# Value projection spread over all eight PSUM banks, with the source-score column moved from the Vector to the Scalar engine

A Trainium2 kernel in raw Bass, reviewed for correctness before it was run.

## The reference

~~~python
import numpy as np
import jax
import jax.numpy as jnp
def _softmax(x, axis=-1):
    return jax.nn.softmax(x, axis=axis)
def _gelu(x):
    return jax.nn.gelu(x, approximate=True)
def _silu(x):
    return jax.nn.silu(x)
def _sigmoid(x):
    return jax.nn.sigmoid(x)
def _layernorm(x, axis=-1, eps=1e-05):
    m = jnp.mean(x, axis=axis, keepdims=True)
    v = jnp.var(x, axis=axis, keepdims=True)
    return (x - m) / jnp.sqrt(v + eps)
def _scatter_add(tgt, idx, src, axis=0):
    return tgt.at[idx].add(src)
def _segment_sum(src, seg, n):
    return jax.ops.segment_sum(src, seg, n)
kernel_name = 'mk_adj_ffn_d1_adj_r2_4898e6'
def setup_inputs(seed: int=0):
    np.random.seed(seed)
    _w = jnp.asarray
    def _rec_inputs():
        import jax
        import jax.numpy as jnp
        _gk = jax.random.key(seed)
        x = -0.0002928 + 1 * jax.random.normal(jax.random.fold_in(_gk, 1), (2048, 256), jnp.float32)
        _a = jax.random.bernoulli(jax.random.fold_in(_gk, 2), 0.000976562, (2048, 2048))
        _a = jnp.logical_or(_a, jnp.swapaxes(_a, -1, -2))
        _a = jnp.logical_or(_a, jnp.eye(2048, dtype=bool))
        _af = _a.astype(jnp.float32)
        adj = _af
        return (x, adj)
    x, adj = _rec_inputs()
    def _L0_gnn_setup():
        import jax, jax.numpy as jnp
        import numpy as np
        IN_C, HID_C = (256, 256)
        ALPHA = 0.2
        N = 4096
        NEG_BIG = -9000000000000000.0
        key = jax.random.key(seed)
        k1, k2, k3, k4, k5, k6, k7 = jax.random.split(key, 7)
        h = jax.random.normal(k1, (N, IN_C), dtype=jnp.float32)
        adj = jax.random.randint(k2, (N, N), 0, 2).astype(jnp.float32)
        gain = np.sqrt(2.0 / (1.0 + ALPHA ** 2))
        lim_W = gain * np.sqrt(6.0 / (2 * IN_C + HID_C))
        W = jax.random.uniform(k3, (2 * IN_C, HID_C), jnp.float32, -lim_W, lim_W)
        lim_a = np.sqrt(1.0 / HID_C)
        a_w = jax.random.uniform(k4, (HID_C,), jnp.float32, -lim_a, lim_a)
        a_b = jax.random.uniform(k5, (), jnp.float32, -lim_a, lim_a)
        lim_fc = np.sqrt(1.0 / IN_C)
        fc_w = jax.random.uniform(k6, (IN_C, HID_C), jnp.float32, -lim_fc, lim_fc)
        fc_b = jax.random.uniform(k7, (HID_C,), jnp.float32, -lim_fc, lim_fc)
        return {'h': h, 'adj': adj, 'W': W, 'a_w': a_w, 'a_b': a_b, 'fc_w': fc_w, 'fc_b': fc_b}
    _L0_gnn_all = _L0_gnn_setup()
    _L0_gnn_in = {k: v for k, v in _L0_gnn_all.items() if k in ('W', 'a_w', 'a_b', 'fc_w', 'fc_b')}
    del _L0_gnn_all
    def _L0_ffn_setup():
        import jax, jax.numpy as jnp
        import numpy as np
        B, T, D, FF, E = (4, 1024, 256, 1024, 8)
        TOP_K = 2
        EPS = 0.01
        key = jax.random.key(seed)
        ks = jax.random.split(key, 7)
        s = 0.02
        return {'x': jax.random.normal(ks[0], (B, T, D), dtype=jnp.float32), 'Wg': jax.random.normal(ks[1], (D, E), dtype=jnp.float32) * s, 'bg': jnp.zeros((E,), dtype=jnp.float32), 'W1': jax.random.normal(ks[2], (E, D, FF), dtype=jnp.float32) * s, 'b1': jnp.zeros((E, FF), dtype=jnp.float32), 'W2': jax.random.normal(ks[3], (E, FF, D), dtype=jnp.float32) * s, 'b2': jnp.zeros((E, D), dtype=jnp.float32)}
    _L0_ffn_all = _L0_ffn_setup()
    _L0_ffn_in = {k: v for k, v in _L0_ffn_all.items() if k in ('Wg', 'bg', 'W1', 'b1', 'W2', 'b2')}
    del _L0_ffn_all
    return {'x': x, 'adj': adj, 'L0_gnn_W': _L0_gnn_in['W'], 'L0_gnn_a_w': _L0_gnn_in['a_w'], 'L0_gnn_a_b': _L0_gnn_in['a_b'], 'L0_gnn_fc_w': _L0_gnn_in['fc_w'], 'L0_gnn_fc_b': _L0_gnn_in['fc_b'], 'L0_ffn_Wg': _L0_ffn_in['Wg'], 'L0_ffn_bg': _L0_ffn_in['bg'], 'L0_ffn_W1': _L0_ffn_in['W1'], 'L0_ffn_b1': _L0_ffn_in['b1'], 'L0_ffn_W2': _L0_ffn_in['W2'], 'L0_ffn_b2': _L0_ffn_in['b2']}
def reference(x, adj, L0_gnn_W, L0_gnn_a_w, L0_gnn_a_b, L0_gnn_fc_w, L0_gnn_fc_b, L0_ffn_Wg, L0_ffn_bg, L0_ffn_W1, L0_ffn_b1, L0_ffn_W2, L0_ffn_b2):
    import jax
    import jax.numpy as jnp
    def _L0_gnn_ref(h, adj, W, a_w, a_b, fc_w, fc_b):
        import jax, jax.numpy as jnp
        import numpy as np
        IN_C, HID_C = (256, 256)
        ALPHA = 0.2
        N = 4096
        NEG_BIG = -9000000000000000.0
        Wh1 = h @ W[:IN_C]
        Wh2 = h @ W[IN_C:]
        s1 = Wh1 @ a_w
        s2 = Wh2 @ a_w
        e = s1[:, None] + s2[None, :] + a_b
        e = jnp.where(e >= 0, e, ALPHA * e)
        e = jnp.where(adj > 0, e, NEG_BIG)
        att = jax.nn.softmax(e, axis=1)
        return att @ (h @ fc_w + fc_b)
    def _L0_ffn_ref(x, Wg, bg, W1, b1, W2, b2):
        import jax, jax.numpy as jnp
        import numpy as np
        B, T, D, FF, E = (4, 1024, 256, 1024, 8)
        TOP_K = 2
        EPS = 0.01
        b, t, d = x.shape
        e = Wg.shape[1]
        logits = jnp.einsum('btd,de->bte', x, Wg) + bg
        gates = jax.nn.softmax(logits, axis=-1)
        vals, idx = jax.lax.top_k(gates, TOP_K)
        vals = vals / (jnp.sum(vals, axis=-1, keepdims=True) + EPS)
        w = jnp.sum(jax.nn.one_hot(idx, e, dtype=x.dtype) * vals[..., None], axis=-2)
        w = w.reshape(-1, e)
        xf = x.reshape(-1, d)
        h = jax.nn.relu(jnp.einsum('nd,edf->enf', xf, W1) + b1[:, None, :])
        y = jnp.einsum('enf,efd->end', h, W2) + b2[:, None, :]
        out = jnp.einsum('ne,end->nd', w, y)
        return out.reshape(b, t, d)
    x = x + _L0_gnn_ref(_layernorm(x, axis=-1), adj, L0_gnn_W, L0_gnn_a_w, L0_gnn_a_b, L0_gnn_fc_w, L0_gnn_fc_b)
    x = x + _L0_ffn_ref(_layernorm(x, axis=-1)[None], L0_ffn_Wg, L0_ffn_bg, L0_ffn_W1, L0_ffn_b1, L0_ffn_W2, L0_ffn_b2)[0]
    return x
_drawn_inputs = setup_inputs
def setup_inputs(seed=0):
    import zlib
    import numpy as np
    out = dict(_drawn_inputs(seed))
    spreads = {'L0_ffn_bg': (0.0, 0.1), 'L0_ffn_b1': (0.0, 0.268), 'L0_ffn_b2': (0.0, 0.1)}
    factors = {}
    for name, (base, spread) in spreads.items():
        noise = np.random.default_rng([zlib.crc32(name.encode()), seed]).standard_normal(out[name].shape)
        drawn = base * np.exp(spread * noise) if base else spread * noise
        out[name] = jnp.asarray(drawn.astype(out[name].dtype))
    for name, factor in factors.items():
        out[name] = (out[name] * factor).astype(out[name].dtype)
    return out
~~~

## The kernel before

This version passed the check below.

Parts that the change does not touch are left out, as marked.

~~~python
from contextlib import ExitStack
import concourse.bass as bass
from concourse import mybir
F32 = mybir.dt.float32
F32R = mybir.dt.float32r
I32 = mybir.dt.int32
ALU = mybir.AluOpType
ACT = mybir.ActivationFunctionType
AXIS = mybir.AxisListType.X
P = 128
SLOPE = 0.2
MASKED = -9000000000000000.0
LN_EPS = 1e-05
GATE_EPS = 0.01
FAR_BELOW = -1.0e30
BANK = 512
def graph_attention_experts(nc, x, adj, gnn_w, a_w, a_b, fc_w, fc_b, gate_w, gate_b, w1, b1, w2, b2, out):
    N, D = x.shape
    E, _, FF = w1.shape
    T = N // P
    DB = D // P
    FB = FF // P
    QUADS = N // BANK
    JQ = BANK // P
    TOPK = 2
    PAIRS = TOPK * N
    TILE = 2 * P
    SLOTS = (PAIRS - E) // P + E
    HALF = E - 1
    FULL = (SLOTS - HALF) // 2
    TILES = FULL + HALF
    TE = T * E
    NO_TOKEN = 2.0 * N
    HBANKS = FB // 2
    B2K = 32 + E
    FCK = 33
    DX = D + 2
    EARLY_ROWS, LATE_ROWS = slice(0, T - 2), slice(T - 2, T)
    HOTS = 4
    WARM_START, WARM_SPLIT, WARM_NORM, WARM_CHOICE, WARM_RANK, WARM_GATHER = 42, 4, 6, 17, 28, 24
    CONSTS = 11
    assert D == 256 and N == 2048 and FB == 8 and TE == P and SLOTS == 2 * FULL + HALF
    ctx = ExitStack()
    with ctx:
        def sb(name, shape, dt=F32):
            return ctx.enter_context(nc.sbuf_tensor(name, shape, dt))
        def sem(name):
            return ctx.enter_context(nc.semaphore(name))
# ... lines 49 to 61 left out
        stats = sb("stats", [P, T, 6])
        moments = sb("moments", [P, T, 2])
        spread = sb("spread", [P, T])
        rstd = sb("rstd", [P, T])
        newton = sb("newton", [P, T])
        centre = sb("centre", [P, T])
        s1_pos = sb("s1_pos", [P, T])
        z_max = sb("z_max", [P, 2])
        relu_max = sb("relu_max", [P, 2])
        e_max = sb("e_max", [P, 2])
        neg_max = sb("neg_max", [P, 2])
        half_sums = sb("half_sums", [P, T, 2])
        row_sum = sb("row_sum", [P, T])
        row_rcp = sb("row_rcp", [P, T])
        ab_col = sb("ab_col", [P, 1])
        gate_ws = sb("gate_ws", [P, DB, E])
        gate_bs = sb("gate_bs", [P, E])
        b1_cols = sb("b1_cols", [P, E * FB])
        b2_parts = sb("b2_parts", [B2K, D], F32R)
        row_expert = sb("row_expert", [P, 1])
        b2_choice = sb("b2_choice", [B2K, TILES])
        b2_select = sb("b2_select", [B2K, P], F32R)
        tile_expert = sb("tile_expert", [1, TILES], I32)
        gather_idx = sb("gather_idx", [P, SLOTS], I32)
        add_idx = sb("add_idx", [P, SLOTS], I32)
        slot_weight = sb("slot_weight", [P, SLOTS])
        gather_now = sb("gather_now", [P, 2, 2], I32)
        add_now = sb("add_now", [P, 2, 2], I32)
        base = (nc.sbuf_base + 31) // 32 * 32
        def at(name, offset, shape, dt=F32):
            return nc.alloc_sbuf_tensor_at(name, shape, dt, offset=base + offset)
        K = 1024
        w1_sb = at("w1_sb", 0, [P, E, DB, FF])
        LOW = E * DB * FF * 4
        w2_sb = at("w2_sb", LOW, [P, E, FB, D])
        A = LOW + E * FB * D * 4
        B, C, X, Z = A + 16 * K, A + 32 * K, A + 48 * K, A + 64 * K
        v_hi = at("v_hi", LOW, [P, T, D], F32R)
        v_lo = at("v_lo", LOW + 16 * K, [P, T, D], F32R)
        s2_rows = at("s2_rows", LOW + 32 * K, [P, N])
        adj_sb = at("adj_sb", LOW + 40 * K, [P, 2, N])
# ... lines 103 to 184 left out
        w2_lo = at("w2_lo", A + 8 * K, [P, FB, D], F32R)
        h_hi = at("h_hi", B, [P, FB, TILE], F32R)
        h_lo = at("h_lo", B + 8 * K, [P, FB, TILE], F32R)
        w1_hi = at("w1_hi", C, [P, DB, FF], F32R)
        w1_lo = at("w1_lo", C + 8 * K, [P, DB, FF], F32R)
        last_hi = at("last_hi", C, [P, FB, D], F32R)
        last_lo = at("last_lo", C + 8 * K, [P, FB, D], F32R)
        w1_full = at("w1_full", C, [P, DB, FF])
        xt_hi = at("xt_hi", X, [P, 2, DB, TILE], F32R)
        xt_lo = at("xt_lo", X + 4 * K, [P, 2, DB, TILE], F32R)
        xt_full = at("xt_full", X, [P, 2, DB, TILE])
        h_full = at("h_full", X + 8 * K, [P, 2, BANK])
        y_sb = at("y_sb", X + 12 * K, [P, 2, 2, D])
        x_rows = at("x_rows", Z, [P, 2, 2, D])
        bank = [ctx.enter_context(nc.psum_tensor(f"bank{i}", [P, BANK], F32)) for i in range(8)]
        turn_bank, attn_bank, wide_bank, value_bank = bank[0:4], bank[4:6], bank[6:8], bank[4:8]
        early_bank = bank[0:6]
        h_bank, y_bank, xt_bank = bank[0:4], bank[4:6], bank[6:8]
        xn2_dram = nc.dram_tensor("xn2_dram", [N, D], F32).ap()
        x_in = [sem(f"x_in{g}") for g in range(4)]; small_in = sem("small_in"); late_in = sem("late_in")
        adj_in = [sem("adj_in0"), sem("adj_in1")]
        w1_in = sem("w1_in"); w2_in = sem("w2_in"); xn2_out = sem("xn2_out"); out_init = sem("out_init")
        rows_in = [sem("rows_in0"), sem("rows_in1")]; added = sem("added")
        consts = sem("consts"); pool_step = sem("pool_step")
        proj_step = sem("proj_step"); c_ready = sem("c_ready")
        ln_var = sem("ln_var"); ln_std = sem("ln_std"); ln_step = sem("ln_step"); ln_done = sem("ln_done"); xn_odd = sem("xn_odd"); xn_even = sem("xn_even"); centre_ready = sem("centre_ready")
        xt_turned = sem("xt_turned"); xt_even = sem("xt_even"); xt_odd = sem("xt_odd")
        xn_t_rounded = sem("xn_t_rounded"); xn_t_ready = sem("xn_t_ready")
        fc_rounded = sem("fc_rounded"); c2_rounded = sem("c2_rounded"); fc_ready = sem("fc_ready"); c2_ready = sem("c2_ready")
        s2_psum = sem("s2_psum"); s2_ready = sem("s2_ready")
        bias_zero = sem("bias_zero"); bias_hi = sem("bias_hi"); bias_ready = sem("bias_ready")
        v_psum = sem("v_psum"); v_hi_ready = sem("v_hi_ready"); v_ready = sem("v_ready")
        b1_turned = sem("b1_turned"); b1_ready = sem("b1_ready")
        s1_ready = sem("s1_ready"); preloaded = sem("preloaded")
        mask_ready = sem("mask_ready"); z_ready = sem("z_ready"); relu_ready = sem("relu_ready")
        e_max_ready = sem("e_max_ready"); e_ready = sem("e_ready"); probs_ready = sem("probs_ready"); sum_ready = sem("sum_ready")
        turned = sem("turned"); pt_hi_ready = sem("pt_hi_ready"); pt_lo_ready = sem("pt_lo_ready")
        attn_psum = sem("attn_psum"); rcp_ready = sem("rcp_ready"); x1_ready = sem("x1_ready")
        logits_psum = sem("logits_psum"); gate_psum = sem("gate_psum"); gate_ready = sem("gate_ready"); route = sem("route"); exp_ready = sem("exp_ready")
        logits_shifted = sem("logits_shifted"); weights_ready = sem("weights_ready")
        chosen_ready = sem("chosen_ready"); totals_psum = sem("totals_psum"); totals_ready = sem("totals_ready")
        position_psum = sem("position_psum"); slots_hot = sem("slots_hot"); rows_hot = sem("rows_hot"); pos_ready = sem("pos_ready"); vals_ready = sem("vals_ready"); slots_psum = sem("slots_psum"); slots_ready = sem("slots_ready"); slots_turned = sem("slots_turned")
        neg_max_ready = sem("neg_max_ready"); b2_zero = sem("b2_zero"); b2_hi = sem("b2_hi"); b2_lo = sem("b2_lo")
        b2_selected = sem("b2_selected"); routed_b1 = sem("routed_b1")
        tables = sem("tables"); experts_known = sem("experts_known"); one_rows = sem("one_rows")
        pool_passed = sem("pool_passed")
        gather_cols = sem("gather_cols"); add_cols = sem("add_cols")
        xt_psum = sem("xt_psum"); x_hi_ready = sem("x_hi_ready"); x_lo_ready = sem("x_lo_ready")
        w1_hi_ready = sem("w1_hi_ready"); w1_lo_ready = sem("w1_lo_ready")
        w2_hi_ready = sem("w2_hi_ready"); w2_lo_ready = sem("w2_lo_ready")
        h_psum = sem("h_psum"); h_full_ready = sem("h_full_ready")
        h_hi_ready = sem("h_hi_ready"); h_lo_ready = sem("h_lo_ready"); h_used = sem("h_used")
        y_ready = sem("y_ready")
        adj_tiles = adj.rearrange("(t p) j -> p t j", p=P)
        x_tiles = x.rearrange("(t p) d -> p t d", p=P)
        out_tiles = out.rearrange("(t p) d -> p t d", p=P)
        xn2_tiles = xn2_dram.rearrange("(t p) d -> p t d", p=P)
        w1_view = w1.rearrange("e (b p) f -> p e b f", p=P)
        w2_view = w2.rearrange("e (b p) d -> p e b d", p=P)
        XG = 4
        SMALL = 6
        LATE = 5
        def half_tile(t):
            return isinstance(t, int) and t >= FULL
        def second_parts(t):
            return (last_hi, last_lo) if isinstance(t, int) and t == TILES - 1 else (w2_hi, w2_lo)
        def done(t, full, half):
            return full * t if not isinstance(t, int) or t <= FULL else full * FULL + half * (t - FULL)
        def per_expert(ap, n=T):
            return ap.unsqueeze(2).to_broadcast([P, n, E])
        block = ctx.enter_context(nc.Block())
        @block.sync
        def _(sp):
# ... lines 258 to 262 left out
            sp.dma_start(fc_ext[:, :, 0:D], fc_w.rearrange("(b p) f -> p b f", p=P)).then_inc(small_in, 16)
            sp.dma_start(ab_col[:, :], a_b.unsqueeze(0).to_broadcast([P, 1])).then_inc(small_in, 16)
            sp.wait_ge(bias_zero, 1)
            sp.dma_start(fcb_raw[0:1, :], fc_b.unsqueeze(0)).then_inc(small_in, 16)
# ... lines 267 to 303 left out
        def _(pool):
# ... lines 305 to 311 left out
            pool.memset(fcb_raw[:, :], 0.0).then_inc(bias_zero, 1)
            pool.memset(fc_ext[:, :, D + 1:DX], 0.0).then_inc(consts, 1)
            pool.wait_ge(pool_step, 2)
            steps[0] = 2
# ... lines 316 to 319 left out
            pool.iota(column[:, :], [[1, P]], base=0, channel_multiplier=0,
                      allow_small_or_imprecise_dtypes=True).then_inc(consts, 1)
            pool.iota(token[:, :], [[P, T]], base=1, channel_multiplier=1,
                      allow_small_or_imprecise_dtypes=True).then_inc(consts, 1)
            pool.iota(id_less[:, :], [[1, E]], base=-E, channel_multiplier=0,
                      allow_small_or_imprecise_dtypes=True).then_inc(consts, 1)
            pool.iota(block_limits[:, :], [[P, T]], base=0, channel_multiplier=0,
                      allow_small_or_imprecise_dtypes=True).then_inc(consts, 1)
            pool.iota(row_expert[:, :], [[0, 1]], base=0, channel_multiplier=1,
                      allow_small_or_imprecise_dtypes=True).then_inc(consts, 1)
            pool.memset(minus_one[:, :], -1.0).then_inc(consts, 1)
            pool.memset(cum_blocks[:, 0:1], 0.0).then_inc(consts, 1)
            pool.memset(cum_pairs[:, 0:1], 0.0).then_inc(consts, 1)
            pool.memset(b2_rows[:, :], 0.0).then_inc(b2_zero, 1)
            pool.wait_ge(consts, CONSTS)
            pool.tensor_copy(ones_r[:, :], ones[0:FCK, :]).then_inc(one_rows, 1)
            pool.wait_ge(small_in, 16 * SMALL)
            pool.wait_ge(one_rows, 1)
            pool.tensor_copy(fcb_parts[:, :], fcb_raw[:, :]).then_inc(bias_hi, 1)
            pool.wait_ge(bias_hi, 1)
            pool.tensor_tensor(fcb_parts[32:FCK, :], fcb_raw[32:FCK, :], fcb_parts[32:FCK, :].bitcast(F32),
# ... lines 341 to 381 left out
            for g in range(HOTS):
# ... lines 383 to 388 left out
                pool.tensor_tensor(slot_vals[:, ks, 1, :], in_slot[:, ks, :], top_w_pairs[:, ks, :], ALU.mult)\
                    .then_inc(vals_ready, 1)
            pool.wait_ge(tables, 1)
            pool.wait_ge(slots_psum, 1)
            def gather(t, par):
# ... lines 394 to 425 left out
            gather(1, 1)
            pool.wait_ge(tables, 3)
            step(-1, 1)
            for t in range(0, 2):
# ... lines 430 to 433 left out
            for t in range(2 * (FULL // 2 - 2), TILES + 1):
                step(t, t % 2)
        def evict_turned(eng, unit, copy, done):
            g, b = unit // DB, unit % DB
            eng.wait_ge(xt_turned, DB * QUADS + unit + 1)
            copy(xn2_t[:, b, g * BANK:(g + 1) * BANK], turn_bank[unit % 4][:, :]).then_inc(done, 1)
        @block.scalar
        def _(act):
            def copy(dst, src):
                return act.activation(dst, src, ACT.Copy)
            def square_root(n, ts):
# ... lines 445 to 450 left out
            def normalise(t, dst, done):
                act.activation(dst[:, t, :], x_sb[:, t, :], ACT.Identity, scale=rstd[:, t:t + 1],
                               bias=centre[:, t:t + 1]).then_inc(done, 1)
            def relu_row(t, par):
                act.wait_ge(z_ready, t + 1)
                act.activation(relu_max[:, par:par + 1], z_max[:, par:par + 1], ACT.Relu,
                               scale=(1 - SLOPE) / SLOPE, bias=s1_pos[:, bass.ds(t, 1)]).then_inc(relu_ready, 1)
            def relu(t, par, half):
                cols = slice(half * N // 2, (half + 1) * N // 2)
                act.activation(relu_part[:, cols], z[:, par, cols], ACT.Relu, scale=(1 - SLOPE) / SLOPE,
                               bias=s1_pos[:, bass.ds(t, 1)]).then_inc(relu_ready, 1)
            def exponent(t, par, half):
                cols = slice(half * N // 2, (half + 1) * N // 2)
# ... lines 464 to 470 left out
            def round_turned(t, q):
                act.wait_ge(turned, 4 * t + q + 1)
                copy(pt_hi[:, q, :], turn_bank[q][:, :]).then_inc(pt_hi_ready, 1)
            def attention(t, par):
                static = isinstance(t, int)
                here = not static or t >= 0
                following = not static or t + 1 < T
# ... lines 478 to 494 left out
                    round_turned(t + 1, 1)
            square_root(1, slice(0, T))
            act.wait_ge(centre_ready, 1)
            for t in range(1, T, 2):
                normalise(t, xn, xn_odd)
            for unit in range(DB * QUADS):
                act.wait_ge(xt_turned, unit + 1)
                copy(xn_t_hi[:, unit % DB, unit // DB * BANK:(unit // DB + 1) * BANK], early_bank[unit % 6][:, :])\
                    .then_inc(xn_t_rounded, 1)
            for c in range(QUADS):
                if c == 2:
                    preload(ACT.Exp, 0)
                act.wait_ge(s2_psum, c + 1)
                act.activation(s2_rows[:, c * BANK:(c + 1) * BANK], wide_bank[c % 2][:, :], ACT.Copy, scale=SLOPE)\
                    .then_inc(s2_ready, 1)
            def round_value(t):
                act.wait_ge(v_psum, t + 1)
                copy(v_hi[:, t, :], value_bank[t % 4][:, 0:D]).then_inc(v_hi_ready, 1)
            for t in range(0, 2):
                round_value(t)
            act.wait_ge(s1_ready, 1)
            relu_row(0, 0)
            relu(0, 0, 0)
            for t in range(2, 4):
                round_value(t)
            relu(0, 0, 1)
            for t in range(4, 8):
                round_value(t)
            exponent(0, 0, 0)
            act.wait_ge(s1_ready, 2)
            relu_row(1, 1)
            relu(1, 1, 0)
            for t in range(8, 10):
# ... lines 528 to 536 left out
            for t in range(14, T):
                round_value(t)
            act.wait_ge(s1_ready, T)
            for t in range(0, 2):
                attention(t, t % 2)
# ... lines 542 to 556 left out
            def gate_rows(g):
                act.wait_ge(gate_psum, g + 1)
                copy(logits_t[:, g * BANK:(g + 1) * BANK], wide_bank[g % 2][0:E, :]).then_inc(gate_ready, 1)
            for g in range(1, QUADS):
                evict_turned(act, DB * g, copy, xt_even)
# ... lines 562 to 568 left out
            act.wait_ge(totals_psum, 1)
            copy(totals[:, :], wide_bank[0][:, 0:P]).then_inc(totals_ready, 1)
            act.wait_ge(b1_turned, 1)
            copy(b1_cols[:, :], wide_bank[1][:, 0:E * FB]).then_inc(b1_ready, 1)
            act.wait_ge(experts_known, 1)
            act.wait_ge(w1_in, 16 * DB * E)
            act.wait_ge(b1_ready, 1)
            def expert_of(t):
                return act.value_load(tile_expert[0:1, bass.ds(t, 1)], min_val=0, max_val=E - 1)
            def round_w1(t, c, e):
# ... lines 579 to 583 left out
                dst = w1_full if half_tile(t) else w1_hi
                copy(dst[:, :, cols].unsqueeze(1), w1_sb[:, bass.ds(e, 1), :, cols]).then_inc(w1_hi_ready, 1)
            def round_w2(t, c, e):
                rows = slice(c * FB // 2, (c + 1) * FB // 2)
# ... lines 588 to 591 left out
                elif not isinstance(t, int) or t > 0:
                    act.wait_ge(h_used, 4 * t + 2 * c - 2)
                copy(second_parts(t)[0][:, rows, :].unsqueeze(1), w2_sb[:, bass.ds(e, 1), rows, :]).then_inc(w2_hi_ready, 1)
            def round_x(t, par):
                n = P if half_tile(t) else TILE
# ... lines 597 to 612 left out
            def weigh(t, par):
# ... lines 614 to 617 left out
                for h in range(n):
                    act.activation(y_sb[:, par, h, :], y_bank[par if half_tile(t) else h][:, 0:D], ACT.Copy,
                                   scale=slot_weight[:, bass.ds(col + h, 1)]).then_inc(y_ready, 1)
            e_first = expert_of(0)
            round_w1(0, 0, e_first)
            round_w1(0, 1, e_first)
            act.wait_ge(slots_psum, 1)
            copy(slots_t[:, :], attn_bank[0][0:2 * SLOTS, 0:P]).then_inc(slots_ready, 1)
            def step(t, par):
                static = isinstance(t, int)
# ... lines 628 to 668 left out
        def _(vec):
# ... lines 670 to 677 left out
            def row_moments(stage, ts):
# ... lines 679 to 681 left out
                vec.wait_ge(ln_done, stage * T + ts.stop)
                vec.tensor_scalar(newton[:, ts], moments[:, ts, 1], LN_EPS, None, ALU.add).then_inc(ln_var, 1)
            def inverse_root(n, ts):
                vec.wait_ge(ln_std, n)
# ... lines 686 to 700 left out
                    statistics(t)
            row_moments(0, slice(0, T))
            inverse_root(1, slice(0, T))
            for t in range(0, T, 2):
                normalise(t, xn)
            vec.wait_ge(small_in, 16 * SMALL)
            for b in range(2 * DB):
                dst = fc_ext[:, b, D:D + 1] if b < DB else c2_cols[:, b - DB:b - DB + 1]
                vec.tensor_tensor_reduce(products[:, b, :], gnn_ws[:, b, :], aw_rows[:, :], 1.0, 0.0,
                                         ALU.mult, ALU.add, dst).then_inc(proj_step, 1)
            vec.wait_ge(proj_step, 2 * DB)
            vec.wait_ge(consts, CONSTS)
            for b in range(DB):
                vec.tensor_scalar(c2_wide[:, b, :], ones[:, :], c2_cols[:, b:b + 1], None, ALU.mult)\
                    .then_inc(c_ready, 1)
            vec.wait_ge(c_ready, DB)
            vec.tensor_copy(c2_hi[:, :, :], c2_wide[:, :, :]).then_inc(c2_rounded, 1)
            vec.wait_ge(c2_rounded, 1)
            vec.tensor_tensor(c2_lo[:, :, :], c2_wide[:, :, :], c2_hi[:, :, :].bitcast(F32), ALU.subtract)\
                .then_inc(c2_ready, 1)
            for unit in range(DB * QUADS):
                blocks = (slice(None), unit % DB, slice(unit // DB * BANK, (unit // DB + 1) * BANK))
                vec.wait_ge(xn_t_rounded, unit + 1)
                vec.tensor_tensor(xn_t_lo[blocks], early_bank[unit % 6][:, :], xn_t_hi[blocks].bitcast(F32),
                                  ALU.subtract).then_inc(xn_t_ready, 1)
            def mask(t, par, turn):
                vec.wait_ge(adj_in[par], 16 * turn + 16)
                vec.tensor_scalar(adj_sb[:, par, :], adj_sb[:, par, :], 0.0, MASKED, ALU.is_le, ALU.mult)\
                    .then_inc(mask_ready, 1)
            def masked(t):
                vec.wait_ge(mask_ready, t + 1)
                if not isinstance(t, int) or t > 1:
                    vec.wait_ge(probs_ready, 2 * t - 2)
            def spread_s2(t, par):
                vec.tensor_tensor_reduce(z[:, par, :], adj_sb[:, par, :], s2_rows[:, :], 1.0, -3.0e38,
                                         ALU.add, ALU.max, z_max[:, par:par + 1]).then_inc(z_ready, 1)
            def rest_turned(t, q):
                vec.wait_ge(pt_hi_ready, 4 * t + q + 1)
                vec.tensor_tensor(pt_lo[:, q, :], turn_bank[q][:, :], pt_hi[:, q, :].bitcast(F32), ALU.subtract)\
                    .then_inc(pt_lo_ready, 1)
            def finish_rows(t, par):
# ... lines 742 to 744 left out
                vec.wait_ge(rcp_ready, t + 1)
                vec.scalar_tensor_tensor(x_sb[:, bass.ds(t, 1), :], attn_bank[par][:, 0:D].unsqueeze(1),
                                         row_rcp[:, bass.ds(t, 1)], x_sb[:, bass.ds(t, 1), :],
                                         ALU.mult, ALU.add).then_inc(x1_ready, 1)
            def attention(t, par, half):
                static = isinstance(t, int)
                here = not static or t >= 0
                following = not static or t + 1 < T
# ... lines 753 to 757 left out
                if ahead:
                    mask(t + 3, 1 - par, half + (3 + par) // 2)
                    masked(t + 3)
                if not static or t > 0:
                    vec.wait_ge(x1_ready, t)
                    statistics(t - 1)
                if here:
                    rest_turned(t, 3)
                if following:
                    rest_turned(t + 1, 0)
                if ahead:
                    spread_s2(t + 3, 1 - par)
                if following:
                    rest_turned(t + 1, 1)
            def rest_value(t):
                vec.wait_ge(v_hi_ready, t + 1)
                vec.tensor_scalar(s1_pos[:, t:t + 1], value_bank[t % 4][:, D:D + 1], ab_col[:, :], 1 - SLOPE,
                                  ALU.add, ALU.mult).then_inc(s1_ready, 1)
                vec.tensor_tensor(v_lo[:, t, :], value_bank[t % 4][:, 0:D], v_hi[:, t, :].bitcast(F32),
                                  ALU.subtract).then_inc(v_ready, 1)
            for t in range(2):
                mask(t, t, 0)
            after(vec.tensor_reduce(same_expert[:, :], ident[:, :].rearrange("p (t e) -> p e t", e=E), AXIS, ALU.add))
            after(vec.tensor_tensor(earlier[:, :, :], below[:, :].rearrange("p (t e) -> p t e", e=E),
                                    same_expert[:, :].unsqueeze(1).to_broadcast([P, T, E]), ALU.mult))
            vec.wait_ge(s2_ready, QUADS)
            masked(0)
            spread_s2(0, 0)
            for t in range(0, 4):
                rest_value(t)
            spread_s2(1, 1)
            for t in range(4, 8):
                rest_value(t)
            mask(2, 0, 1)
            for t in range(8, 12):
                rest_value(t)
            masked(2)
            spread_s2(2, 0)
            rest_value(12)
            rest_turned(0, 0)
            rest_value(13)
            rest_turned(0, 1)
            for t in range(14, T):
                rest_value(t)
            for t in range(0, 2):
                attention(t, t % 2, t // 2)
            with vec.Fori(1, T // 2 - 2) as k:
                for par in range(2):
                    attention(2 * k + par, par, k)
            for t in range(T - 4, T - 1):
                attention(t, t % 2, t // 2)
            row_moments(1, EARLY_ROWS)
            rest_turned(T - 1, 2)
            inverse_root(2, EARLY_ROWS)
            rest_turned(T - 1, 3)
            finish_rows(T - 2, 0)
            vec.wait_ge(probs_ready, 2 * T)
            for t in range(0, T - 2, 2):
                normalise(t, xn2)
            vec.wait_ge(x1_ready, T - 1)
# ... lines 818 to 830 left out
            vec.wait_ge(logits_psum, 1)
            after(vec.tensor_tensor(logits[:, :, :], attn_bank[0][:, 0:TE].rearrange("p (t e) -> p t e", e=E),
                                    grid(gate_bs[:, :], 1), ALU.add))
            def choose(k, src, hot):
# ... lines 835 to 905 left out
            after(vec.tensor_reduce(ended_sum[:, :], ended[:, :, :], AXIS, ALU.add))
            vec.tensor_copy(tile_expert[:, :], ended_sum[0:1, :]).then_inc(experts_known, 1)
            after(vec.tensor_scalar(row_expert[32:64, :], row_expert[32:64, :], -32.0, None, ALU.add))
            after(vec.tensor_scalar(b2_choice[:, :], ended_sum[0:B2K, :], row_expert[0:B2K, :], None, ALU.is_equal))
            vec.wait_ge(experts_known, 1)
            def expert_of(t):
                return vec.value_load(tile_expert[0:1, bass.ds(t, 1)], min_val=0, max_val=E - 1)
# ... lines 913 to 920 left out
            slot_token = attn_bank[1][:, 0:SLOTS]
            vec.tensor_scalar(gather_idx[:, :], slot_token, -1.0, 0.0, ALU.add, ALU.max).then_inc(tables, 1)
            after(vec.tensor_scalar(slot_empty[:, :], slot_token, 0.0, NO_TOKEN, ALU.is_equal, ALU.mult))
            vec.scalar_tensor_tensor(add_idx[:, :], slot_token, -1.0, slot_empty[:, :], ALU.add, ALU.add)\
                .then_inc(tables, 1)
            vec.tensor_copy(slot_weight[:, :], attn_bank[1][:, SLOTS:2 * SLOTS]).then_inc(tables, 1)
            rest_w1(0, 1, e_first)
            def rest_w2(t, c, e):
# ... lines 929 to 997 left out
        def _(pe):
            def turn_rows(stage, unit):
                g, b = unit // DB, unit % DB
                src, banks = (xn2, turn_bank) if stage else (xn, early_bank)
                if b == 0:
                    pe.wait_ge(xn_even, stage * T // 2 + 2 * g + 2)
                    pe.wait_ge(xn_odd, stage * T // 2 + 2 * g + 2)
                if stage and unit >= 4:
                    pe.wait_ge(xt_odd if b else xt_even, unit // 2 - 1)
                elif unit >= 6:
# ... lines 1008 to 1011 left out
                mm.then_inc(xt_turned, 1)
            def keep_busy(n, spare_bank=turn_bank[0]):
                for _ in range(n):
                    pe.matmul(spare_bank[:, 0:P], ident[:, :], ones[:, :], start=True, stop=True)
            pe.wait_ge(consts, CONSTS)
            keep_busy(WARM_START)
            def spread_rows(c):
                pe.wait_ge(xn_t_ready, DB * c + DB)
                if c >= 2:
                    pe.wait_ge(s2_ready, c - 1)
                passes = [(left, right, b) for b in range(DB)
                          for left, right in ((c2_hi, xn_t_hi), (c2_hi, xn_t_lo), (c2_lo, xn_t_hi))]
                for n, (left, right, b) in enumerate(passes):
                    mm = pe.matmul(wide_bank[c % 2][:, :], left[:, b, :], right[:, b, c * BANK:(c + 1) * BANK],
                                   start=(n == 0), stop=(n == len(passes) - 1))
                mm.then_inc(s2_psum, 1)
            for unit in range(6):
                turn_rows(0, unit)
            keep_busy(WARM_SPLIT, wide_bank[0])
            pe.wait_ge(c2_ready, 1)
            spread_rows(0)
            for b in range(DB):
                turn_rows(0, 6 + b)
            for c in range(1, QUADS):
                spread_rows(c)
            def value(t):
                if 2 <= t < 4:
                    pe.wait_ge(s2_ready, t + 1)
                if t >= 4:
                    pe.wait_ge(v_ready, t - 3)
                passes = [(left, right, b) for b in range(DB)
                          for left, right in ((xn_t_hi, fc_hi), (xn_t_hi, fc_lo), (xn_t_lo, fc_hi))]
                for n, (left, right, b) in enumerate(passes):
                    pe.matmul(value_bank[t % 4][:, 0:DX], left[:, b, t * P:(t + 1) * P], right[:, b, :],
                              start=(n == 0), stop=False)
                pe.matmul(value_bank[t % 4][:, 0:D], ones_r[:, :], fcb_parts[:, :], start=False, stop=True)\
                    .then_inc(v_psum, 1)
            def turn(t, par, q):
                if q % 2 == 0:
                    pe.wait_ge(probs_ready, 2 * t + q // 2 + 1)
                if not isinstance(t, int) or t > 0:
                    pe.wait_ge(pt_lo_ready, 4 * t + q - 3)
                for j in range(JQ):
                    c = (JQ * q + j) * P
                    mm = pe.transpose(turn_bank[q][:, j * P:(j + 1) * P], probs[:, par, c:c + P], ident[:, :])
                mm.then_inc(turned, 1)
            def attend(t, par, q):
                if q == 0 and (not isinstance(t, int) or t > 1):
                    pe.wait_ge(x1_ready, t - 1)
                pe.wait_ge(pt_lo_ready, 4 * t + q + 1)
                for j in range(JQ):
                    block_j = JQ * q + j
                    cols = slice(j * P, (j + 1) * P)
                    passes = ((pt_hi, v_hi), (pt_hi, v_lo), (pt_lo, v_hi))
                    for n, (left, right) in enumerate(passes):
                        mm = pe.matmul(attn_bank[par][:, 0:D], left[:, q, cols], right[:, block_j, :],
                                       start=(block_j == 0 and n == 0), stop=(block_j == T - 1 and n == 2))
                if q == QUADS - 1:
                    mm.then_inc(attn_psum, 1)
            def attention(t, par):
                for q in range(QUADS):
                    attend(t, par, q)
                    if not isinstance(t, int) or t + 1 < T:
                        turn(t + 1, 1 - par, q)
            pe.wait_ge(fc_ready, 1)
            pe.wait_ge(one_rows, 1)
            pe.wait_ge(bias_ready, 1)
            for t in range(T - 4):
                value(t)
            for q in range(QUADS):
                turn(0, 0, q)
            for t in range(T - 4, T):
                value(t)
            pe.wait_ge(v_ready, T)
            for t in range(0, 2):
                attention(t, t % 2)
            with pe.Fori(1, T // 2 - 2) as k:
                for par in range(2):
                    attention(2 * k + par, par)
            for t in range(T - 4, T):
                attention(t, t % 2)
            def gate(g):
                pe.wait_ge(xt_even, g + 1)
                pe.wait_ge(xt_odd, g + 1)
                if g >= 2:
                    pe.wait_ge(gate_ready, g - 1)
                for b in range(DB):
                    mm = pe.matmul(wide_bank[g % 2][0:E, :], gate_ws[:, b, :], xn2_t[:, b, g * BANK:(g + 1) * BANK],
                                   start=(b == 0), stop=(b == DB - 1))
                mm.then_inc(gate_psum, 1)
            pe.wait_ge(late_in, 16 * LATE)
            pe.wait_ge(x1_ready, T - 1)
            for g in range(QUADS):
                for b in range(DB):
                    turn_rows(1, DB * g + b)
                if g == 1:
                    keep_busy(WARM_NORM, attn_bank[0])
                if g > 0:
                    gate(g - 1)
            gate(QUADS - 1)
            for t in range(T):
                if t % JQ == 0:
                    pe.wait_ge(gate_ready, t // JQ + 1)
                mm = pe.transpose(attn_bank[0][:, t * E:(t + 1) * E], logits_t[:, t * P:(t + 1) * P],
                                  ident[0:E, 0:E])
            mm.then_inc(logits_psum, 1)
            pe.transpose(wide_bank[1][:, 0:E * FB], b1_raw[:, :], ident[0:E * FB, 0:E * FB]).then_inc(b1_turned, 1)
            keep_busy(WARM_CHOICE)
            pe.wait_ge(chosen_ready, 1)
            hot = chosen[:, :, :].rearrange("p t e -> p (t e)")
            pe.matmul(wide_bank[0][:, 0:P], hot, ones[:, :], start=True, stop=True).then_inc(totals_psum, 1)
            pe.matmul(attn_bank[1][:, 0:TE], below[:, :], hot, start=True, stop=False)
            pe.wait_ge(totals_ready, 1)
# ... lines 1125 to 1233 left out
_INS = ["x", "adj", "L0_gnn_W", "L0_gnn_a_w", "L0_gnn_a_b", "L0_gnn_fc_w", "L0_gnn_fc_b", "L0_ffn_Wg",
        "L0_ffn_bg", "L0_ffn_W1", "L0_ffn_b1", "L0_ffn_W2", "L0_ffn_b2"]
def kernel(**inputs):
# ... lines 1237 to 1241 left out
    for name in _INS:
        a = np.ascontiguousarray(inputs[name]).reshape(np.shape(inputs[name]) or (1,))
        arrays[name] = a
        args.append(nc.dram_tensor(name, a.shape, mybir.dt.from_np(a.dtype), kind="ExternalInput").ap())
    shape = arrays["x"].shape
    args.append(nc.dram_tensor("out", shape, F32, kind="ExternalOutput").ap())
# ... lines 1248 to 1250 left out
~~~

## The change

The value phase used four PSUM banks in rotation, so TensorE soon waited for evictions. The change gives the sixteen value tiles a bank order over all eight banks, with the waits rewritten to match. The per-row score column `s1_pos` is now produced on the Scalar engine as `0.8 * s1 + ab_pos`, where the Vector engine computes `ab_pos = 0.8 * a_b` once beforehand. The Vector engine then keeps only the low-part subtraction per tile, and its third `spread_s2` is deferred until all value tiles are drained.

~~~diff
--- before.py
+++ after.py
@@ -73,8 +73,9 @@
         half_sums = sb("half_sums", [P, T, 2])
         row_sum = sb("row_sum", [P, T])
         row_rcp = sb("row_rcp", [P, T])
         ab_col = sb("ab_col", [P, 1])
+        ab_pos = sb("ab_pos", [P, 1])
         gate_ws = sb("gate_ws", [P, DB, E])
         gate_bs = sb("gate_bs", [P, E])
         b1_cols = sb("b1_cols", [P, E * FB])
         b2_parts = sb("b2_parts", [B2K, D], F32R)
@@ -196,10 +197,11 @@
         h_full = at("h_full", X + 8 * K, [P, 2, BANK])
         y_sb = at("y_sb", X + 12 * K, [P, 2, 2, D])
         x_rows = at("x_rows", Z, [P, 2, 2, D])
         bank = [ctx.enter_context(nc.psum_tensor(f"bank{i}", [P, BANK], F32)) for i in range(8)]
-        turn_bank, attn_bank, wide_bank, value_bank = bank[0:4], bank[4:6], bank[6:8], bank[4:8]
+        turn_bank, attn_bank, wide_bank = bank[0:4], bank[4:6], bank[6:8]
         early_bank = bank[0:6]
+        value_bank = (bank[4:6] + bank[0:4] + bank[6:8]) + bank[4:8] + bank[4:8]
         h_bank, y_bank, xt_bank = bank[0:4], bank[4:6], bank[6:8]
         xn2_dram = nc.dram_tensor("xn2_dram", [N, D], F32).ap()
         x_in = [sem(f"x_in{g}") for g in range(4)]; small_in = sem("small_in"); late_in = sem("late_in")
         adj_in = [sem("adj_in0"), sem("adj_in1")]
@@ -225,9 +227,9 @@
         chosen_ready = sem("chosen_ready"); totals_psum = sem("totals_psum"); totals_ready = sem("totals_ready")
         position_psum = sem("position_psum"); slots_hot = sem("slots_hot"); rows_hot = sem("rows_hot"); pos_ready = sem("pos_ready"); vals_ready = sem("vals_ready"); slots_psum = sem("slots_psum"); slots_ready = sem("slots_ready"); slots_turned = sem("slots_turned")
         neg_max_ready = sem("neg_max_ready"); b2_zero = sem("b2_zero"); b2_hi = sem("b2_hi"); b2_lo = sem("b2_lo")
         b2_selected = sem("b2_selected"); routed_b1 = sem("routed_b1")
-        tables = sem("tables"); experts_known = sem("experts_known"); one_rows = sem("one_rows")
+        tables = sem("tables"); experts_known = sem("experts_known"); one_rows = sem("one_rows"); ab_ready = sem("ab_ready")
         pool_passed = sem("pool_passed")
         gather_cols = sem("gather_cols"); add_cols = sem("add_cols")
         xt_psum = sem("xt_psum"); x_hi_ready = sem("x_hi_ready"); x_lo_ready = sem("x_lo_ready")
         w1_hi_ready = sem("w1_hi_ready"); w1_lo_ready = sem("w1_lo_ready")
@@ -506,11 +508,14 @@
                     preload(ACT.Exp, 0)
                 act.wait_ge(s2_psum, c + 1)
                 act.activation(s2_rows[:, c * BANK:(c + 1) * BANK], wide_bank[c % 2][:, :], ACT.Copy, scale=SLOPE)\
                     .then_inc(s2_ready, 1)
+            act.wait_ge(ab_ready, 1)
             def round_value(t):
                 act.wait_ge(v_psum, t + 1)
-                copy(v_hi[:, t, :], value_bank[t % 4][:, 0:D]).then_inc(v_hi_ready, 1)
+                act.activation(s1_pos[:, t:t + 1], value_bank[t][:, D:D + 1], ACT.Identity, scale=1 - SLOPE,
+                               bias=ab_pos[:, :]).then_inc(s1_ready, 1)
+                copy(v_hi[:, t, :], value_bank[t][:, 0:D]).then_inc(v_hi_ready, 1)
             for t in range(0, 2):
                 round_value(t)
             act.wait_ge(s1_ready, 1)
             relu_row(0, 0)
@@ -712,8 +717,9 @@
             vec.wait_ge(consts, CONSTS)
             for b in range(DB):
                 vec.tensor_scalar(c2_wide[:, b, :], ones[:, :], c2_cols[:, b:b + 1], None, ALU.mult)\
                     .then_inc(c_ready, 1)
+            vec.tensor_scalar(ab_pos[:, :], ab_col[:, :], 1 - SLOPE, None, ALU.mult).then_inc(ab_ready, 1)
             vec.wait_ge(c_ready, DB)
             vec.tensor_copy(c2_hi[:, :, :], c2_wide[:, :, :]).then_inc(c2_rounded, 1)
             vec.wait_ge(c2_rounded, 1)
             vec.tensor_tensor(c2_lo[:, :, :], c2_wide[:, :, :], c2_hi[:, :, :].bitcast(F32), ALU.subtract)\
@@ -770,11 +776,9 @@
                 if following:
                     rest_turned(t + 1, 1)
             def rest_value(t):
                 vec.wait_ge(v_hi_ready, t + 1)
-                vec.tensor_scalar(s1_pos[:, t:t + 1], value_bank[t % 4][:, D:D + 1], ab_col[:, :], 1 - SLOPE,
-                                  ALU.add, ALU.mult).then_inc(s1_ready, 1)
-                vec.tensor_tensor(v_lo[:, t, :], value_bank[t % 4][:, 0:D], v_hi[:, t, :].bitcast(F32),
+                vec.tensor_tensor(v_lo[:, t, :], value_bank[t][:, 0:D], v_hi[:, t, :].bitcast(F32),
                                   ALU.subtract).then_inc(v_ready, 1)
             for t in range(2):
                 mask(t, t, 0)
             after(vec.tensor_reduce(same_expert[:, :], ident[:, :].rearrange("p (t e) -> p e t", e=E), AXIS, ALU.add))
@@ -785,21 +789,19 @@
             spread_s2(0, 0)
             for t in range(0, 4):
                 rest_value(t)
             spread_s2(1, 1)
-            for t in range(4, 8):
+            for t in range(4, 12):
                 rest_value(t)
             mask(2, 0, 1)
-            for t in range(8, 12):
-                rest_value(t)
-            masked(2)
-            spread_s2(2, 0)
             rest_value(12)
             rest_turned(0, 0)
             rest_value(13)
             rest_turned(0, 1)
             for t in range(14, T):
                 rest_value(t)
+            masked(2)
+            spread_s2(2, 0)
             for t in range(0, 2):
                 attention(t, t % 2, t // 2)
             with vec.Fori(1, T // 2 - 2) as k:
                 for par in range(2):
@@ -1034,18 +1036,18 @@
                 turn_rows(0, 6 + b)
             for c in range(1, QUADS):
                 spread_rows(c)
             def value(t):
-                if 2 <= t < 4:
-                    pe.wait_ge(s2_ready, t + 1)
-                if t >= 4:
-                    pe.wait_ge(v_ready, t - 3)
+                if 6 <= t < 8:
+                    pe.wait_ge(s2_ready, t - 3)
+                if t >= 8:
+                    pe.wait_ge(v_ready, t - 3 if t >= 10 else t - 7)
                 passes = [(left, right, b) for b in range(DB)
                           for left, right in ((xn_t_hi, fc_hi), (xn_t_hi, fc_lo), (xn_t_lo, fc_hi))]
                 for n, (left, right, b) in enumerate(passes):
-                    pe.matmul(value_bank[t % 4][:, 0:DX], left[:, b, t * P:(t + 1) * P], right[:, b, :],
+                    pe.matmul(value_bank[t][:, 0:DX], left[:, b, t * P:(t + 1) * P], right[:, b, :],
                               start=(n == 0), stop=False)
-                pe.matmul(value_bank[t % 4][:, 0:D], ones_r[:, :], fcb_parts[:, :], start=False, stop=True)\
+                pe.matmul(value_bank[t][:, 0:D], ones_r[:, :], fcb_parts[:, :], start=False, stop=True)\
                     .then_inc(v_psum, 1)
             def turn(t, par, q):
                 if q % 2 == 0:
                     pe.wait_ge(probs_ready, 2 * t + q // 2 + 1)
@@ -1057,8 +1059,10 @@
                 mm.then_inc(turned, 1)
             def attend(t, par, q):
                 if q == 0 and (not isinstance(t, int) or t > 1):
                     pe.wait_ge(x1_ready, t - 1)
+                if isinstance(t, int) and t == 0:
+                    pe.wait_ge(v_ready, T if q == 0 else T)
                 pe.wait_ge(pt_lo_ready, 4 * t + q + 1)
                 for j in range(JQ):
                     block_j = JQ * q + j
                     cols = slice(j * P, (j + 1) * P)
@@ -1077,13 +1081,13 @@
             pe.wait_ge(one_rows, 1)
             pe.wait_ge(bias_ready, 1)
             for t in range(T - 4):
                 value(t)
+            pe.wait_ge(v_ready, 6)
             for q in range(QUADS):
                 turn(0, 0, q)
             for t in range(T - 4, T):
                 value(t)
-            pe.wait_ge(v_ready, T)
             for t in range(0, 2):
                 attention(t, t % 2)
             with pe.Fori(1, T // 2 - 2) as k:
                 for par in range(2):
~~~

## The check

The check is the build for the chip, then a run in the instruction-level simulator with its race detector on. The run must end, and the outputs must be finite and agree with the reference within bounds. The ways it can end:

A. it passes
B. a data race: two accesses to the same memory (SBUF, PSUM or DRAM) that nothing orders, a PSUM bank conflict among them
C. a semaphore race: a wait that different increments can meet, or an increment or clear that is not ordered with a wait and can change what the wait sees
D. deadlock or hang: instructions wait on each other for ever, whether the build finds the cycle, the simulator stops, or the run times out
E. NaN or inf turns up in an output or on the way
F. wrong values: finite, but they differ from the reference by more than the check allows
G. a read of memory that was never written or still holds another tile's data, or an access out of bounds
H. the build refuses the kernel: no space, an operand or instruction that the hardware rules do not allow, or a check of the builder such as low-precision accumulation
I. the chip stops the program with an error

## The review, before the run

**PSUM banks.** `value_bank = (bank[4:6] + bank[0:4] + bank[6:8]) + bank[4:8] + bank[4:8]` has 16 entries for T = 16. Tiles 0–15 map to banks 4, 5, 0, 1, 2, 3, 6, 7, 4, 5, 6, 7, 4, 5, 6, 7.

- Tiles 0–5 reuse the `early_bank` banks. `spread_rows(3)` waited for `xn_t_ready` 8, so all eight transposed units, including units 6 and 7 in banks 0 and 1, have been read. Safe.
- Tiles 6 and 7 reuse `wide_bank`, whose last tenants are spread chunks 2 and 3. `s2_ready, t - 3` gives 3 and 4. Safe.
- Tiles 8 and 9 follow tiles 0 and 1. `t - 7` gives 1 and 2. Safe.
- Tiles 10–15 follow tiles 6–11. `t - 3` gives 7 to 12. Safe.
- `turn(0, 0, q)` overwrites banks 0–3, last used by tiles 2–5. `pe.wait_ge(v_ready, 6)` covers tile 5.
- `attend(0, 0, 0)` overwrites bank 4, last used by tile 12. The wait for `v_ready` T now sits inside `attend`. `T if q == 0 else T` is odd but harmless, and `attend(1)` follows it in PE order.

**Scalar and Vector reads of one bank.** ScalarE reads column D, then columns 0:D, and the second read increments `v_hi_ready`. VectorE waits for that before its own read, then raises `v_ready` for PE. The column read has no direct edge to PE; it relies on in-order completion on ScalarE. The passing version used the same idiom on VectorE, with the column read followed by the read that raised `v_ready`.

**`s1_pos` and `s1_ready`.** Writer, reader and only visible incrementer are now all ScalarE, 16 increments in order. Waits of 1, 2 and T precede the uses of column 0, column 1 and the rest. VectorE ordering that these waits used to carry is still supplied by `z_ready` in `relu_row`, and `turned` protects `pt_hi` reuse through PE's `pt_lo_ready` waits.

**`ab_pos`.** VectorE writes it after `small_in` reaches 96, so `ab_col` has landed. ScalarE waits for `ab_ready` before `round_value`. VectorE reaches that write without needing anything ScalarE does after the wait. No cycle.

**Vector reordering.** `mask(2)` and `spread_s2(2, 0)` move later, so the danger is a ScalarE instruction that needs `z_ready` 3 before `round_value(15)`.

- The visible prelude uses only `relu_row(0, 0)` and `relu_row(1, 1)`, needing 1 and 2.
- `spread_s2(1, 1)` still follows `rest_value(3)`, which needs only ScalarE work placed before `relu_row(1, 1)`.
- `rest_value(12)`, `rest_turned(0, 0)`, `rest_value(13)`, `rest_turned(0, 1)` keep their order against PE's turns and `value(12)`.
- Old lines 528–536 are hidden. Nine lines fit the remaining rounds up to 13, the second halves of `relu(1)` and `exponent(0)`, and two `round_turned` calls. `relu_row(2)` then belongs to `attention(0)`, after all rounds.
- `masked(2)` still waits for `mask_ready` 3 and `probs_ready` 2, so `z[:, 0]` is free.

PE waits before attention are equal to or looser than before, so PE adds no new cycle.

**Same-engine visibility.** `spread_s2(1, 1)` needs `mask(1)` finished. That still follows from `z_ready` 1, ScalarE's `round_value(2)`, then `v_hi_ready` 3.

**Numerics and build.** `0.8*s1 + 0.8*ab` equals `(s1 + ab)*0.8` up to rounding. Each value group starts with `start=True` in a bank with no other open group, so no written-bits are shared. Identity with a `[P, 1]` bias is already used in `normalise`. One semaphore and one four-byte column are added. The visible fixed regions end at `base` + 196 KiB; the Trainium skill's SBUF page gives about 208 KiB usable.

**Least trust:** the deferred `spread_s2(2, 0)` against the hidden ScalarE prelude, then the indirect ordering of the column read.

A 0.91, B 0.03, C 0.01, D 0.03, E 0.002, F 0.01, G 0.003, H 0.004, I 0.001

Forecast: A.

## The result

The version passed the check.

## Which parts matter

Each of these was run through the same check:

- the change without its part at lines 1061 to 1085 (from `pe.wait_ge(pt_lo_ready, 4 * t + q + 1)`) of the kernel before: passed the check

## Why

The change holds because each bank's next writer still waits for its last reader, with counts that match the new 16-entry order. Tiles 0–15 sit in banks 4, 5, 0, 1, 2, 3, 6, 7, 4, 5, 6, 7, 4, 5, 6, 7.

**Reuse among value tiles.** Tiles 8 and 9 overwrite tiles 0 and 1, and `t - 7` gives 1 and 2. Tiles 10–15 overwrite tiles 6–11, and `t - 3` gives 7 to 12. Each count is exactly the one that VectorE raises after draining the old tile. Using `t - 7` for tile 10 would wait for 3, while tile 6 is drained only at 7. That would be a race on bank 6 (not run).

**Entry from the spread phase.** Tiles 6 and 7 take the wide banks after chunks 2 and 3, so `pe.wait_ge(s2_ready, t - 3)` asks for 3 and 4. The visible code raises `s2_ready` four times. Keeping the old `t + 1` would ask for 7 and 8, and PE would hang (not run).

**Turns into banks 0–3.** `turn(0, 0, q)` now overwrites banks that held tiles 2–5. The new `pe.wait_ge(v_ready, 6)` covers tile 5, but it is redundant. `value(11)` comes earlier in PE order and already waits for `v_ready` 8. The run without the part at lines 1061 to 1085 drops that line and passes.

**Entry to attention.** `attend` at t = 0 waits for `v_ready` T, four times over. That orders the write into bank 4 after tile 12 is drained, and all of `v_hi` and `v_lo` before use. Leaving the part out also puts back the old `pe.wait_ge(v_ready, T)` before the attention loop. The pass therefore shows the two places to be interchangeable, not that the wait can be dropped.

**Two readers of a bank.** ScalarE reads column D and then columns 0:D. Only the second read raises `v_hi_ready`, which `rest_value` waits for before VectorE reads, and VectorE's `v_ready` releases PE. Raising `v_hi_ready` on the column read instead would let VectorE read `v_hi` before the copy has written it (not run).

**The score column.** ScalarE now both writes and reads `s1_pos`. The retained waits on `s1_ready` for 1, 2 and T put the writes before their use as bias. `ab_pos` is ordered by `act.wait_ge(ab_ready, 1)`, and `ab_col` had landed before VectorE read it. 0.8·s1 + 0.8·a_b equals 0.8·(s1 + a_b) up to rounding, and the run stayed within the check's bounds.

**Deferred `spread_s2(2, 0)`.** Its `z_ready` increment is the third. The visible ScalarE prelude asks for only 1 and 2, and the passing run shows no cycle. A ScalarE wait for the third ahead of `round_value(15)` would have closed one (not run).

**Not settled.** The only part left out was the attention-entry waits together with `pe.wait_ge(v_ready, 6)` before the turns. No run removes the value waits, the `ab_ready` wait or the Vector reordering alone, so no run shows whether each of them is needed. Nothing shown measures whether the change is faster.

## On a chip

The simulator pass does not show that the bank hand-offs hold under real timing: the Trainium skill's PSUM page says that two engines on one bank and quadrant at once raise an error on the chip, reads against reads included. In the hand-offs among the value tiles, the column read on ScalarE is ordered ahead of VectorE and PE by the in-order copy behind it, and no run on a chip is shown.

## The review in hindsight

The forecast of A was right. The deciding step was writing out all sixteen banks and matching each wait to the previous tenant: "Tiles 8 and 9 follow tiles 0 and 1. `t - 7` gives 1 and 2", and "Tiles 10–15 follow tiles 6–11. `t - 3` gives 7 to 12".

One step was right but could have gone further: the review closed the turns with "`pe.wait_ge(v_ready, 6)` covers tile 5". That is true, but it credits a line that does no work. The review's own count of 8 for `value(11)`, which precedes the turns in PE order, already covers tiles 2–5. The run with the part left out confirms it.

The least-trusted place, the deferred `spread_s2(2, 0)`, was argued partly from the length of an omitted range. The pass agrees with that argument, but the visible code alone could not have proved it.

## What to carry to other kernels

When a rotation becomes an irregular table of banks, write out the bank of every tile. For each entry, find the previous tenant and the exact semaphore count that marks it drained, including tenants from the phases before and after. Before crediting a new wait, look for an earlier wait on the same engine and the same semaphore that already demands at least that count, as `value(11)` does here. When reading a run with a part left out, check what it restores as well as what it removes.
